# Restructured loops around the first two layer-1 units: partial unrolling on the Scalar, Vector and Tensor engines, with a named hidden-layer buffer

A Trainium2 kernel in raw Bass, reviewed for correctness before it was run.

## The reference

~~~python
import numpy as np
import jax
import jax.numpy as jnp
def _softmax(x, axis=-1):
    return jax.nn.softmax(x, axis=axis)
def _gelu(x):
    return jax.nn.gelu(x, approximate=True)
def _silu(x):
    return jax.nn.silu(x)
def _sigmoid(x):
    return jax.nn.sigmoid(x)
def _layernorm(x, axis=-1, eps=1e-05):
    m = jnp.mean(x, axis=axis, keepdims=True)
    v = jnp.var(x, axis=axis, keepdims=True)
    return (x - m) / jnp.sqrt(v + eps)
def _scatter_add(tgt, idx, src, axis=0):
    return tgt.at[idx].add(src)
def _segment_sum(src, seg, n):
    return jax.ops.segment_sum(src, seg, n)
kernel_name = 'mk_dlrm_tower_d1_rec_r8_a2825f'
def setup_inputs(seed: int=0):
    np.random.seed(seed)
    _w = jnp.asarray
    def _rec_inputs():
        import jax
        import jax.numpy as jnp
        _tk = jax.random.key(seed)
        dense_ctx = jax.random.normal(jax.random.fold_in(_tk, 190), (512, 16), jnp.float32)
        ids = jnp.stack([jax.random.randint(jax.random.fold_in(_tk, 200 + f), (512,), 0, v, jnp.int32) for f, v in enumerate([1250, 1250, 1250, 1250, 1000, 12500, 1250, 1000])], axis=1)
        tbl_0 = 0.05 * jax.random.normal(jax.random.fold_in(_tk, 500 + 0), (1250, 1024), jnp.float32)
        tbl_1 = 0.05 * jax.random.normal(jax.random.fold_in(_tk, 500 + 1), (1250, 1024), jnp.float32)
        tbl_2 = 0.05 * jax.random.normal(jax.random.fold_in(_tk, 500 + 2), (1250, 1024), jnp.float32)
        tbl_3 = 0.05 * jax.random.normal(jax.random.fold_in(_tk, 500 + 3), (1250, 1024), jnp.float32)
        tbl_4 = 0.05 * jax.random.normal(jax.random.fold_in(_tk, 500 + 4), (1000, 1024), jnp.float32)
        tbl_5 = 0.05 * jax.random.normal(jax.random.fold_in(_tk, 500 + 5), (12500, 1024), jnp.float32)
        tbl_6 = 0.05 * jax.random.normal(jax.random.fold_in(_tk, 500 + 6), (1250, 1024), jnp.float32)
        tbl_7 = 0.05 * jax.random.normal(jax.random.fold_in(_tk, 500 + 7), (1000, 1024), jnp.float32)
        _rk = jax.random.fold_in(_tk, 7)
        W_top1 = 0.0310087 * jax.random.normal(jax.random.fold_in(_tk, 801), (1040, 512), jnp.float32)
        W_top2 = 0.0441942 * jax.random.normal(jax.random.fold_in(_tk, 802), (512, 256), jnp.float32)
        W_top3 = 0.0625 * jax.random.normal(jax.random.fold_in(_tk, 803), (256, 1), jnp.float32)
        b_top1 = jnp.zeros((512,), jnp.float32)
        b_top2 = jnp.zeros((256,), jnp.float32)
        return (dense_ctx, ids, tbl_0, tbl_1, tbl_2, tbl_3, tbl_4, tbl_5, tbl_6, tbl_7, W_top1, b_top1, W_top2, b_top2, W_top3)
    dense_ctx, ids, tbl_0, tbl_1, tbl_2, tbl_3, tbl_4, tbl_5, tbl_6, tbl_7, W_top1, b_top1, W_top2, b_top2, W_top3 = _rec_inputs()
    def _L0_rec_setup():
        import jax, jax.numpy as jnp
        import numpy as np
        B, F, H = (1024, 8, 1024)
        def _linear_params(key, fan_in, fan_out):
            kw, kb = jax.random.split(key)
            w = jax.random.normal(kw, (fan_in, fan_out), dtype=jnp.float32) * 0.02
            b = jax.random.normal(kb, (fan_out,), dtype=jnp.float32) * 0.02
            return (w, b)
        key = jax.random.key(seed)
        ks = jax.random.split(key, 7)
        field_vectors = jax.random.normal(ks[0], (B, F, H), dtype=jnp.float32)
        Wn1, bn1 = _linear_params(ks[1], H, H)
        Wn2, bn2 = _linear_params(ks[2], H, H)
        Wa1, ba1 = _linear_params(ks[3], 2 * H, H)
        Wa2, ba2 = _linear_params(ks[4], H, H)
        Wo1, bo1 = _linear_params(ks[5], 2 * H, H)
        Wo2, bo2 = _linear_params(ks[6], H, H)
        not_idx = jnp.array([2, 3], dtype=jnp.int64)
        and_pairs = jnp.array([[0, 1], [2, 3]], dtype=jnp.int64)
        or_pairs = jnp.array([[4, 5]], dtype=jnp.int64)
        return {'field_vectors': field_vectors, 'Wn1': Wn1, 'bn1': bn1, 'Wn2': Wn2, 'bn2': bn2, 'Wa1': Wa1, 'ba1': ba1, 'Wa2': Wa2, 'ba2': ba2, 'Wo1': Wo1, 'bo1': bo1, 'Wo2': Wo2, 'bo2': bo2, 'not_idx': not_idx, 'and_pairs': and_pairs, 'or_pairs': or_pairs}
    _L0_rec_all = _L0_rec_setup()
    _L0_rec_in = {k: v for k, v in _L0_rec_all.items() if k in ('Wn1', 'bn1', 'Wn2', 'bn2', 'Wa1', 'ba1', 'Wa2', 'ba2', 'Wo1', 'bo1', 'Wo2', 'bo2', 'not_idx', 'and_pairs', 'or_pairs')}
    del _L0_rec_all
    return {'dense_ctx': dense_ctx, 'ids': ids, 'tbl_0': tbl_0, 'tbl_1': tbl_1, 'tbl_2': tbl_2, 'tbl_3': tbl_3, 'tbl_4': tbl_4, 'tbl_5': tbl_5, 'tbl_6': tbl_6, 'tbl_7': tbl_7, 'W_top1': W_top1, 'b_top1': b_top1, 'W_top2': W_top2, 'b_top2': b_top2, 'W_top3': W_top3, 'L0_rec_Wn1': _L0_rec_in['Wn1'], 'L0_rec_bn1': _L0_rec_in['bn1'], 'L0_rec_Wn2': _L0_rec_in['Wn2'], 'L0_rec_bn2': _L0_rec_in['bn2'], 'L0_rec_Wa1': _L0_rec_in['Wa1'], 'L0_rec_ba1': _L0_rec_in['ba1'], 'L0_rec_Wa2': _L0_rec_in['Wa2'], 'L0_rec_ba2': _L0_rec_in['ba2'], 'L0_rec_Wo1': _L0_rec_in['Wo1'], 'L0_rec_bo1': _L0_rec_in['bo1'], 'L0_rec_Wo2': _L0_rec_in['Wo2'], 'L0_rec_bo2': _L0_rec_in['bo2'], 'L0_rec_not_idx': _L0_rec_in['not_idx'], 'L0_rec_and_pairs': _L0_rec_in['and_pairs'], 'L0_rec_or_pairs': _L0_rec_in['or_pairs']}
def reference(dense_ctx, ids, tbl_0, tbl_1, tbl_2, tbl_3, tbl_4, tbl_5, tbl_6, tbl_7, W_top1, b_top1, W_top2, b_top2, W_top3, L0_rec_Wn1, L0_rec_bn1, L0_rec_Wn2, L0_rec_bn2, L0_rec_Wa1, L0_rec_ba1, L0_rec_Wa2, L0_rec_ba2, L0_rec_Wo1, L0_rec_bo1, L0_rec_Wo2, L0_rec_bo2, L0_rec_not_idx, L0_rec_and_pairs, L0_rec_or_pairs):
    import jax
    import jax.numpy as jnp
    def _L0_rec_ref(field_vectors, Wn1, bn1, Wn2, bn2, Wa1, ba1, Wa2, ba2, Wo1, bo1, Wo2, bo2, not_idx, and_pairs, or_pairs):
        import jax, jax.numpy as jnp
        import numpy as np
        B, F, H = (1024, 8, 1024)
        def _linear_params(key, fan_in, fan_out):
            kw, kb = jax.random.split(key)
            w = jax.random.normal(kw, (fan_in, fan_out), dtype=jnp.float32) * 0.02
            b = jax.random.normal(kb, (fan_out,), dtype=jnp.float32) * 0.02
            return (w, b)
        num_fields = field_vectors.shape[1]
        x_not = jnp.take(field_vectors, not_idx, axis=1)
        t = jnp.tanh(jax.nn.relu(x_not @ Wn1 + bn1) @ Wn2 + bn2)
        iv = field_vectors.at[:, not_idx, :].set(t)
        def pair_fuse(pairs, W1, b1, W2, b2):
            v = jnp.concatenate([jnp.take(iv, pairs[:, 0], axis=1), jnp.take(iv, pairs[:, 1], axis=1)], axis=-1)
            return jax.nn.relu(v @ W1 + b1) @ W2 + b2
        and_out = pair_fuse(and_pairs, Wa1, ba1, Wa2, ba2)
        or_out = pair_fuse(or_pairs, Wo1, bo1, Wo2, bo2)
        processed = jnp.zeros((num_fields,), dtype=field_vectors.dtype).at[and_pairs.reshape(-1)].set(1.0).at[or_pairs.reshape(-1)].set(1.0)
        remaining = 1.0 - processed
        sum_res = and_out.sum(axis=1) + or_out.sum(axis=1) + jnp.einsum('bfh,f->bh', iv, remaining)
        count = and_pairs.shape[0] + or_pairs.shape[0] + remaining.sum()
        return sum_res / count
    e = jnp.stack([tbl_0[ids[:, 0]], tbl_1[ids[:, 1]], tbl_2[ids[:, 2]], tbl_3[ids[:, 3]], tbl_4[ids[:, 4]], tbl_5[ids[:, 5]], tbl_6[ids[:, 6]], tbl_7[ids[:, 7]]], axis=1)
    z = _L0_rec_ref(e, L0_rec_Wn1, L0_rec_bn1, L0_rec_Wn2, L0_rec_bn2, L0_rec_Wa1, L0_rec_ba1, L0_rec_Wa2, L0_rec_ba2, L0_rec_Wo1, L0_rec_bo1, L0_rec_Wo2, L0_rec_bo2, L0_rec_not_idx, L0_rec_and_pairs, L0_rec_or_pairs)
    z = z.reshape(z.shape[0], -1)
    h = jnp.concatenate([z, dense_ctx], axis=1)
    h = jnp.maximum(h @ W_top1 + b_top1, 0.0)
    h = jnp.maximum(h @ W_top2 + b_top2, 0.0)
    y = h @ W_top3
    return y
_drawn_inputs = setup_inputs
def setup_inputs(seed=0):
    import zlib
    import numpy as np
    out = dict(_drawn_inputs(seed))
    spreads = {'b_top1': (0.0, 0.1), 'b_top2': (0.0, 0.1)}
    factors = {'tbl_0': 4.332,
     'tbl_1': 4.528,
     'tbl_2': 8.0,
     'tbl_3': 8.0,
     'tbl_4': 4.766,
     'tbl_5': 4.729,
     'L0_rec_Wn1': 8.0,
     'L0_rec_bn1': 8.0,
     'L0_rec_Wn2': 8.0,
     'L0_rec_bn2': 8.0,
     'L0_rec_Wa1': 2.948,
     'L0_rec_ba1': 3.815,
     'L0_rec_Wo1': 3.554,
     'L0_rec_bo1': 7.943,
     'L0_rec_Wo2': 2.855}
    for name, (base, spread) in spreads.items():
        noise = np.random.default_rng([zlib.crc32(name.encode()), seed]).standard_normal(out[name].shape)
        drawn = base * np.exp(spread * noise) if base else spread * noise
        out[name] = jnp.asarray(drawn.astype(out[name].dtype))
    for name, factor in factors.items():
        out[name] = (out[name] * factor).astype(out[name].dtype)
    return out
~~~

## The kernel before

This version passed the check below.

~~~python
from contextlib import ExitStack
import concourse.bass as bass
from concourse import mybir
FP32 = mybir.dt.float32
FP32R = mybir.dt.float32r
INT32 = mybir.dt.int32
ALU = mybir.AluOpType
ACT = mybir.ActivationFunctionType
AX = mybir.AxisListType
P = 128
B = 512
F = 8
H = 1024
KT = H // P
Q = 4
QC = H // Q
GROUPS = B // 32
BT = B // P
D1, D2, DENSE = 512, 256, 16
SLOTS = 8
PAIR_SLOTS = SLOTS - 2
STAGE = 4
BUFS = 5
SLOT_BUF = [0, 3, 4, 3, 2, 4, 2, 4]
T0_BUF, T1_BUF, AND_BUF, OR_BUF, Z_BUF, TOP_BUF = 0, 1, 3, 2, 4, 0
UNIT_WEIGHTS = [0, 0, 1, 1, 2, 3, 2, 3, 4, 5, 6, 7]
UNITS = len(UNIT_WEIGHTS)
UNIT_FILLS = [1, 2, 3, None, 4, 5, None, 6, 7, None, None, None]
FILL_NEEDS = [0, 0, 0, 2, 4, 5, 7, 8]
TOP1_PIECES = D1 // P
PIECES = UNITS * KT + TOP1_PIECES + 1
WEIGHT_BLOCKS = 8 * KT + TOP1_PIECES + 1
NOT_EV, AND0_EV, AND1_EV, OR_EV, FINAL_EV = 4 * KT, 5 * KT, 6 * KT, 7 * KT, 8 * KT
BN1, BN2, BA1, BO1, BA2, BO2, BT1, BT2, W3 = 0, 8, 16, 24, 32, 40, 48, 52, 54
COLS = 56
C_ROW4, C_ROW, C_FIELD, C_BUF, C_IDENT = 0, 8, 16, 24, 32
CONSTS = C_IDENT + P
def dlrm_tower(nc, table, ids_by_group, ids_by_tile, picks, weights, cols, consts, dense_t, w_dense, out, zero_row):
    table_quarters = table.rearrange("v (q c) -> (v q) c", q=Q)
    with ExitStack() as ctx:
        def sb(name, shape, dt):
            return ctx.enter_context(nc.sbuf_tensor(name, shape, dt))
        def sem(name):
            return ctx.enter_context(nc.semaphore(name))
        X = sb("X", [P, BUFS, 2, KT, B], FP32R)
        V = sb("V", [P, KT, B], FP32)
        w_raw = sb("w_raw", [P, 2, KT * P], FP32)
        W = sb("W", [P, 2, 2, KT, P], FP32R)
        gathered = sb("gathered", [P, STAGE, QC], FP32)
        turned = sb("turned", [P, 2, KT, 32], FP32)
        ident = sb("ident", [P, P], FP32R)
        col = sb("col", [P, COLS], FP32)
        rows = sb("rows", [P, SLOTS, GROUPS], INT32)
        rows_rest = sb("rows_rest", [P, BT, F], INT32)
        tab = sb("tab", [P, 8], INT32)
        inv = sb("inv", [P, 1], FP32)
        final_bias = sb("final_bias", [P, KT], FP32)
        PS = ctx.enter_context(nc.psum_tensor("PS", [P, KT, B], FP32))
        Vf = V[:, :, :].rearrange("p k b -> p (k b)")
        turned_f = turned[:, :, :, :].rearrange("p e k b -> p e (k b)")
        W_f = W[:, :, :, :, :].rearrange("p r s k m -> p r s (k m)")
        at = [0]
        def scratch(n):
            at[0] += n
            return Vf[:, at[0] - n:at[0]]
        cst = scratch(CONSTS)
        ids_g = scratch(GROUPS * F)
        ids_t = scratch(BT * F)
        pick_i = scratch(SLOTS)
        pick_f = scratch(SLOTS)
        idf = scratch(GROUPS * F)
        row4 = scratch(GROUPS * F)
        prod0 = scratch(GROUPS * F)
        prods = scratch((SLOTS - 1) * GROUPS * F)
        rows_f = scratch(SLOTS * GROUPS)
        hot = scratch(SLOTS * F)
        idtf = scratch(BT * F)
        in_pair = scratch(F)
        rest = scratch(F)
        is_not = scratch(F)
        wx = scratch(F)
        tmp8 = scratch(F)
        both = scratch(2 * PAIR_SLOTS * F)
        sel = scratch(2 * PAIR_SLOTS)
        buf_f = scratch(PAIR_SLOTS)
        buf_d = scratch(PAIR_SLOTS)
        wt_prod = scratch(2 * F)
        wt = scratch(2)
        same = scratch(1)
        cnt = scratch(1)
        dense_sb = Vf[0:DENSE, 0:B]
        w_dense_sb = Vf[0:DENSE, B:B + D1]
        h2 = [Vf[:, 2 * B + B * k:3 * B + B * k] for k in range(D2 // P)]
        y_sb = Vf[0:1, 4 * B:5 * B]
        ids_in, consts_in, cols_in, dense_in, out_done = (
            sem(n) for n in ("ids_in", "consts_in", "cols_in", "dense_in", "out_done"))
        chain = sem("chain")
        rows0_ready, rows_ready, rest_rows_ready, tab_ready, setup_done = (
            sem(n) for n in ("rows0_ready", "rows_ready", "rest_rows_ready", "tab_ready", "setup_done"))
        raw_in = [sem(f"raw_in{r}") for r in range(2)]
        w_hi, w_lo = sem("w_hi"), sem("w_lo")
        piece_done = sem("piece_done")
        gather_in = [sem(f"gather_in{r}") for r in range(STAGE)]
        x_turned, x_hi, x_lo = sem("x_turned"), sem("x_hi"), sem("x_lo")
        relu_ready, sum_ready = sem("relu_ready"), sem("sum_ready")
        full_out = sem("full_out")
        ev_hi, ev_lo = sem("ev_hi"), sem("ev_lo")
        rest_in = [sem(f"rest_in{b}") for b in range(BT)]
        rest_used = sem("rest_used")
        top2_done, h2_ready, y_done, y_ready = (sem(n) for n in ("top2_done", "h2_ready", "y_done", "y_ready"))
        block = ctx.enter_context(nc.Block())
        @block.sync
        def _(sp):
            sp.dma_start(pick_i.bitcast(INT32), picks.partition_broadcast(P)).then_inc(ids_in, 16)
            for q in range(Q):
                sp.dma_start(ids_g[32 * q:32 * q + 32, :].bitcast(INT32), ids_by_group).then_inc(ids_in, 16)
            def load_piece(block_index, slot):
                return sp.dma_start(w_raw[:, slot, :],
                                    weights[bass.ds(block_index, 1), :, :].rearrange("o p c -> p (o c)"))\
                    .then_inc(raw_in[slot], 16)
            load_piece(0, 0)
            load_piece(1, 1)
            for u in range(UNITS):
                with sp.Fori(1 if u == 0 else 0, KT // 2) as i:
                    for r in range(2):
                        sp.wait_ge(w_lo, i * 2 + (KT * u + r - 1))
                        load_piece(i * 2 + (KT * UNIT_WEIGHTS[u] + r), r)
            for n in range(TOP1_PIECES + 1):
                sp.wait_ge(w_lo, UNITS * KT + n - 1)
                load_piece(8 * KT + n, n % 2)
                if n == 1:
                    sp.wait_ge(rest_used, 1)
                    sp.dma_start(dense_sb, dense_t).then_inc(dense_in, 16)
                    sp.dma_start(w_dense_sb, w_dense).then_inc(dense_in, 16)
            sp.wait_ge(y_ready, 1)
            sp.dma_start(out.rearrange("b o -> o b"), y_sb).then_inc(out_done, 16)
            sp.wait_ge(out_done, 16)
        @block.gpsimd
        def _(pool):
            for s in range(SLOTS):
                if s == 0:
                    pool.wait_ge(rows0_ready, 1)
                if s == 1:
                    pool.wait_ge(rows_ready, 1)
                for g in range(GROUPS):
                    c = s * GROUPS + g
                    if c >= STAGE:
                        pool.wait_ge(x_turned, c - STAGE + 1)
                    pool.indirect_dma_start(
                        gathered[:, c % STAGE, :], None, table_quarters,
                        bass.IndirectOffsetOnAxis(ap=rows[:, s, g:g + 1], axis=0),
                    ).then_inc(gather_in[c % STAGE], 16)
            pool.wait_ge(rest_rows_ready, 1)
            pool.wait_ge(ev_lo, AND1_EV)
            for f in range(F):
                for b in range(BT):
                    if f:
                        pool.wait_ge(rest_in[b], 16 * f)
                    pool.indirect_dma_start(
                        Vf[:, H * b:H * (b + 1)], None, table,
                        bass.IndirectOffsetOnAxis(ap=rows_rest[:, b, f:f + 1], axis=0),
                        compute_op=ALU.add if f else ALU.bypass,
                    ).then_inc(rest_in[b], 16)
        @block.scalar
        def _(act):
            act.dma_start(cst, consts).then_inc(consts_in, 16)
            act.dma_start(ids_t.bitcast(INT32), ids_by_tile).then_inc(consts_in, 16)
            act.dma_start(col[:, :], cols).then_inc(cols_in, 16)
            def split_hi(piece, slot, raw_count, done):
                act.wait_ge(raw_in[slot], raw_count)
                if done is not None:
                    act.wait_ge(piece_done, done)
                nc.scalar.activation(W_f[:, slot, 0, :], w_raw[:, slot, :], ACT.Copy).then_inc(w_hi, 1)
            def fill_hi(s, g, e):
                act.wait_ge(x_turned, g + (s * GROUPS + 1))
                nc.scalar.activation(X[:, SLOT_BUF[s], 0, :, bass.ds(g * 32, 32)], turned[:, e, :, :],
                                     ACT.Copy).then_inc(x_hi, 1)
            def evacuate(bank, piece_count, func, bias, scale, buf, tile, full_count):
                act.wait_ge(piece_done, piece_count)
                psum = PS[:, bass.ds(bank, 1), :].rearrange("p o b -> p (o b)")
                hi = X[:, buf, 0, bass.ds(tile, 1), :].rearrange("p o b -> p (o b)")
                nc.scalar.activation(psum, psum, func, bias=bias, scale=scale).then_inc(full_out, 1)
                act.wait_ge(full_out, full_count)
                nc.scalar.activation(hi, psum, ACT.Copy).then_inc(ev_hi, 1)
            split_hi(0, 0, 16, None)
            with act.Fori(0, GROUPS // 2) as i:
                for e in range(2):
                    fill_hi(0, i * 2 + e, e)
            act.wait_ge(cols_in, 16)
            act.wait_ge(setup_done, 1)
            for u in range(UNITS):
                fill = UNIT_FILLS[u]
                if fill is not None and FILL_NEEDS[fill]:
                    act.wait_ge(piece_done, KT * FILL_NEEDS[fill])
                with act.Fori(0, KT // 2) as i:
                    for r in range(2):
                        m = i * 2 + r
                        piece = i * 2 + (KT * u + r)
                        nxt = (r + 1) % 2
                        split_hi(piece + 1, nxt, i * 16 + 16 * (KT * u // 2 + 1 + r), piece)
                        if fill is not None:
                            for e in range(2):
                                fill_hi(fill, i * 4 + (2 * r + e), e)
                        if u in (0, 1):
                            evacuate(m, piece + 1, ACT.Relu, col[:, bass.ds(m + BN1, 1)], 1.0, 1 + u, m, m + (KT * u + 1))
                        elif u in (2, 3):
                            evacuate(m, piece + 1, ACT.Tanh, col[:, bass.ds(m + BN2, 1)], 1.0, u - 2, m, m + (KT * u + 1))
                        elif u == 7:
                            psum = PS[:, bass.ds(m, 1), :].rearrange("p o b -> p (o b)")
                            act.wait_ge(piece_done, piece + 1)
                            nc.scalar.activation(psum, psum, ACT.Relu, bias=col[:, bass.ds(m + BA1, 1)])\
                                .then_inc(relu_ready, 1)
                            act.wait_ge(sum_ready, m + 1)
                            nc.scalar.activation(X[:, AND_BUF, 0, bass.ds(m, 1), :].rearrange("p o b -> p (o b)"),
                                                 V[:, bass.ds(m, 1), :].rearrange("p o b -> p (o b)"),
                                                 ACT.Copy).then_inc(ev_hi, 1)
                        elif u == 9:
                            evacuate(m, piece + 1, ACT.Relu, col[:, bass.ds(m + BO1, 1)], 1.0, OR_BUF, m, m + (4 * KT + 1))
                        elif u == 11:
                            evacuate(m, piece + 1, ACT.Identity, final_bias[:, bass.ds(m, 1)], inv[:, 0:1],
                                     Z_BUF, m, m + (5 * KT + 1))
            base = UNITS * KT
            for n in range(TOP1_PIECES):
                split_hi(base + n + 1, (n + 1) % 2, 16 * ((base + n + 1) // 2 + 1), base + n)
                evacuate(n, base + n + 1, ACT.Relu, col[:, BT1 + n:BT1 + n + 1], 1.0, TOP_BUF, n,
                         6 * KT + n + 1)
            for n in range(D2 // P):
                act.wait_ge(top2_done, n + 1)
                nc.scalar.activation(h2[n], PS[:, 4 + n, :], ACT.Relu, bias=col[:, BT2 + n:BT2 + n + 1])\
                    .then_inc(h2_ready, 1)
            act.wait_ge(y_done, 1)
            nc.scalar.activation(y_sb, PS[0:1, 6, :], ACT.Copy).then_inc(y_ready, 1)
        @block.vector
        def _(dve):
            links = [0]
            def link(ins):
                links[0] += 1
                ins.then_inc(chain, 1)
                dve.wait_ge(chain, links[0])
            V_ = nc.vector
            gf = "p (g f) -> p g f"
            sf = "p (s f) -> p s f"
            field_of = cst[:, C_FIELD:C_FIELD + F]
            dve.wait_ge(ids_in, 16 * (1 + Q))
            dve.wait_ge(consts_in, 32)
            V_.tensor_copy(pick_f, pick_i.bitcast(INT32))
            link(V_.tensor_copy(idf, ids_g.bitcast(INT32)))
            V_.tensor_tensor(hot.rearrange(sf, f=F), pick_f.unsqueeze(2).broadcast_to([P, SLOTS, F]),
                             field_of.unsqueeze(1).broadcast_to([P, SLOTS, F]), ALU.is_equal)
            link(V_.scalar_tensor_tensor(out=row4.rearrange(gf, f=F), in0=idf.rearrange(gf, f=F), scalar=float(Q),
                                         in1=cst[:, C_ROW4:C_ROW4 + F].unsqueeze(1).broadcast_to([P, GROUPS, F]),
                                         op0=ALU.mult, op1=ALU.add))
            link(V_.tensor_tensor(prod0.rearrange(gf, f=F), row4.rearrange(gf, f=F),
                                  hot[:, 0:F].unsqueeze(1).broadcast_to([P, GROUPS, F]), ALU.mult))
            link(V_.tensor_reduce(rows_f[:, 0:GROUPS], prod0.rearrange(gf, f=F), AX.X, ALU.add))
            V_.tensor_copy(rows[:, 0, :], rows_f[:, 0:GROUPS]).then_inc(rows0_ready, 1)
            hot1 = hot.rearrange(sf, f=F)
            for s in range(1, SLOTS):
                part = prods[:, (s - 1) * GROUPS * F:s * GROUPS * F].rearrange(gf, f=F)
                last = V_.tensor_tensor(part, row4.rearrange(gf, f=F),
                                        hot1[:, s, :].unsqueeze(1).broadcast_to([P, GROUPS, F]), ALU.mult)
            link(last)
            link(V_.tensor_reduce(rows_f[:, GROUPS:], prods.rearrange("p (n f) -> p n f", f=F), AX.X, ALU.add))
            V_.tensor_copy(rows[:, 1:SLOTS, :].rearrange("p s g -> p (s g)"), rows_f[:, GROUPS:])\
                .then_inc(rows_ready, 1)
            def weights_and_buffers():
                V_.tensor_copy(idtf, ids_t.bitcast(INT32))
                V_.tensor_copy(ident[:, :], cst[:, C_IDENT:C_IDENT + P])
                V_.tensor_reduce(in_pair, hot[:, 2 * F:].rearrange("p (s f) -> p f s", f=F), AX.X, ALU.max)
                link(V_.tensor_tensor(is_not, hot[:, 0:F], hot[:, F:2 * F], ALU.max))
                link(V_.tensor_scalar(rest, in_pair, -1.0, 1.0, ALU.mult, ALU.add))
                V_.tensor_reduce(cnt, rest, AX.X, ALU.add)
                link(V_.tensor_tensor(tmp8, rest, is_not, ALU.mult))
                link(V_.tensor_tensor(wx, rest, tmp8, ALU.subtract))
                link(V_.tensor_scalar(cnt, cnt, 1.0, float(PAIR_SLOTS // 2), ALU.mult, ALU.add))
                link(V_.reciprocal(inv[:, :], cnt))
                bf = "p (b f) -> p b f"
                r3 = idtf.rearrange(bf, f=F)
                link(V_.tensor_tensor(r3, r3, cst[:, C_ROW:C_ROW + F].unsqueeze(1).broadcast_to([P, BT, F]), ALU.add))
                link(V_.scalar_tensor_tensor(out=r3, in0=r3, scalar=-float(zero_row),
                                             in1=wx.unsqueeze(1).broadcast_to([P, BT, F]),
                                             op0=ALU.add, op1=ALU.mult))
                V_.tensor_scalar(rows_rest[:, :, :], r3, 1.0, float(zero_row), ALU.mult, ALU.add)\
                    .then_inc(rest_rows_ready, 1)
                for j in range(2):
                    last = V_.tensor_tensor(
                        both[:, j * PAIR_SLOTS * F:(j + 1) * PAIR_SLOTS * F].rearrange(sf, f=F),
                        hot1[:, 2:, :], hot1[:, j, :].unsqueeze(1).broadcast_to([P, PAIR_SLOTS, F]), ALU.mult)
                    last = V_.tensor_tensor(wt_prod[:, j * F:(j + 1) * F], hot1[:, j, :], rest, ALU.mult)
                link(V_.tensor_tensor(tmp8, hot1[:, 0, :], hot1[:, 1, :], ALU.mult))
                V_.tensor_reduce(sel, both.rearrange("p (n f) -> p n f", f=F), AX.X, ALU.add)
                V_.tensor_reduce(wt, wt_prod.rearrange("p (n f) -> p n f", f=F), AX.X, ALU.add)
                link(V_.tensor_reduce(same, tmp8, AX.X, ALU.add))
                link(V_.tensor_scalar(same, same, -1.0, 1.0, ALU.mult, ALU.add))
                link(V_.tensor_tensor(wt[:, 0:1], wt[:, 0:1], same, ALU.mult))
                link(V_.tensor_copy(buf_f, cst[:, C_BUF:C_BUF + PAIR_SLOTS]))
                for j, t_buf in enumerate((T0_BUF, T1_BUF)):
                    link(V_.tensor_scalar(buf_d, buf_f, -1.0, float(t_buf), ALU.mult, ALU.add))
                    link(V_.tensor_tensor(buf_d, buf_d, sel[:, j * PAIR_SLOTS:(j + 1) * PAIR_SLOTS], ALU.mult))
                    link(V_.tensor_tensor(buf_f, buf_f, buf_d, ALU.add))
                V_.tensor_copy(tab[:, 0:PAIR_SLOTS], buf_f)
                V_.tensor_copy(tab[:, PAIR_SLOTS:PAIR_SLOTS + 2], wt).then_inc(tab_ready, 1)
                dve.wait_ge(cols_in, 16)
                link(V_.scalar_tensor_tensor(out=final_bias[:, :], in0=col[:, BA2:BA2 + KT], scalar=2.0,
                                             in1=col[:, BO2:BO2 + KT], op0=ALU.mult, op1=ALU.add))
                V_.tensor_scalar(final_bias[:, :], final_bias[:, :], inv[:, 0:1], None, ALU.mult)\
                    .then_inc(setup_done, 1)
            def turn(s, g, stage, count, e):
                dve.wait_ge(gather_in[stage], count)
                V_.transpose(turned_f[:, e, :], gathered[:, stage, :]).then_inc(x_turned, 1)
            def fill_lo(s, g, e):
                dve.wait_ge(x_hi, g + (s * GROUPS + 1))
                sl = bass.ds(g * 32, 32)
                V_.tensor_tensor(X[:, SLOT_BUF[s], 1, :, sl], turned[:, e, :, :],
                                 X[:, SLOT_BUF[s], 0, :, sl].bitcast(FP32), ALU.subtract).then_inc(x_lo, 1)
            def split_lo(slot, count):
                dve.wait_ge(w_hi, count)
                V_.tensor_tensor(W_f[:, slot, 1, :], w_raw[:, slot, :], W_f[:, slot, 0, :].bitcast(FP32),
                                 ALU.subtract).then_inc(w_lo, 1)
            def evacuate_lo(bank, hi_count, buf, tile):
                dve.wait_ge(ev_hi, hi_count)
                V_.tensor_tensor(X[:, buf, 1, bass.ds(tile, 1), :].rearrange("p o b -> p (o b)"),
                                 PS[:, bass.ds(bank, 1), :].rearrange("p o b -> p (o b)"),
                                 X[:, buf, 0, bass.ds(tile, 1), :].rearrange("p o b -> p (o b)").bitcast(FP32),
                                 ALU.subtract).then_inc(ev_lo, 1)
            split_lo(0, 1)
            with dve.Fori(0, GROUPS // STAGE) as i:
                for r in range(2):
                    dve.wait_ge(x_lo, i * 4 + 2 * r)
                    for e in range(2):
                        turn(0, i * 4 + (2 * r + e), 2 * r + e, i * 16 + 16, e)
                    for e in range(2):
                        fill_lo(0, i * 4 + (2 * r + e), e)
            weights_and_buffers()
            out_buf = {0: 1, 1: 2, 2: T0_BUF, 3: T1_BUF, 9: OR_BUF, 11: Z_BUF}
            hi_before = {0: 0, 1: KT, 2: 2 * KT, 3: 3 * KT, 7: 4 * KT, 9: 5 * KT, 11: 6 * KT}
            for u in range(UNITS):
                fill = UNIT_FILLS[u]
                with dve.Fori(0, KT // 2) as i:
                    for r in range(2):
                        m = i * 2 + r
                        piece = i * 2 + (KT * u + r)
                        if fill is not None:
                            dve.wait_ge(x_lo, i * 4 + (fill * GROUPS + 2 * r))
                            for e in range(2):
                                turn(fill, None, 2 * r + e, i * 16 + (fill * GROUPS // STAGE + 1) * 16, e)
                        split_lo((r + 1) % 2, piece + 2)
                        if fill is not None:
                            for e in range(2):
                                fill_lo(fill, i * 4 + (2 * r + e), e)
                        psum = PS[:, bass.ds(m, 1), :].rearrange("p o b -> p (o b)")
                        v_m = V[:, bass.ds(m, 1), :].rearrange("p o b -> p (o b)")
                        if u == 5:
                            dve.wait_ge(piece_done, piece + 1)
                            V_.tensor_scalar(v_m, psum, col[:, bass.ds(m + BA1, 1)], 0.0, ALU.add, ALU.max)\
                                .then_inc(ev_lo, 1)
                        elif u == 7:
                            dve.wait_ge(relu_ready, m + 1)
                            V_.tensor_tensor(v_m, psum, v_m, ALU.add).then_inc(sum_ready, 1)
                            hi = X[:, AND_BUF, 0, bass.ds(m, 1), :].rearrange("p o b -> p (o b)")
                            dve.wait_ge(ev_hi, m + (hi_before[u] + 1))
                            V_.tensor_tensor(X[:, AND_BUF, 1, bass.ds(m, 1), :].rearrange("p o b -> p (o b)"),
                                             v_m, hi.bitcast(FP32), ALU.subtract).then_inc(ev_lo, 1)
                        elif u in out_buf:
                            evacuate_lo(m, m + (hi_before[u] + 1), out_buf[u], m)
            base = UNITS * KT
            for n in range(TOP1_PIECES):
                split_lo((n + 1) % 2, base + n + 2)
                evacuate_lo(n, 7 * KT + n + 1, TOP_BUF, n)
        @block.tensor
        def _(pe):
            def product(bank, slot, x, k_tiles, start, stop, w_of=lambda s, k: (s, k)):
                for k in range(k_tiles):
                    for n, (ws, xs) in enumerate(((0, 0), (0, 1), (1, 0))):
                        last = nc.tensor.matmul(PS[:, bank, :], w_of(slot, ws, k), x(xs, k),
                                                start=start and k == 0 and n == 0,
                                                stop=stop and k == k_tiles - 1 and n == 2)
                return last
            def w_piece(slot, ws, k):
                return W[:, slot, ws, k, :]
            def unit(first_piece, x, start, stop, bank_free):
                for m in range(KT):
                    pe.wait_ge(w_lo, first_piece + (m + 1))
                    if bank_free is not None and start:
                        pe.wait_ge(ev_lo, bank_free + (m + 1))
                    product(m, m % 2, x, KT, start, stop, w_piece).then_inc(piece_done, 1)
            with pe.Fori(0, 2) as layer:
                for j in range(2):
                    pe.wait_ge(x_lo, GROUPS * (j + 1))
                    pe.wait_ge(ev_lo, layer * (KT * (j + 1)))
                    buf = layer if j == 0 else layer * -1 + 3
                    for m in range(KT):
                        pe.wait_ge(w_lo, layer * (2 * KT) + (KT * j + m + 1))
                        if j == 0:
                            pe.wait_ge(ev_lo, layer * (KT + m + 1))
                        else:
                            pe.wait_ge(ev_lo, layer * (2 * KT) + (m + 1))
                        product(m, m % 2, lambda xs, k, b=buf: X[:, bass.ds(b, 1), xs, k, :].rearrange(
                            "p o b -> p (o b)"), KT, True, True, w_piece).then_inc(piece_done, 1)
            pe.wait_ge(tab_ready, 1)
            pe.wait_ge(ev_lo, NOT_EV)
            with pe.Fori(0, 3) as g:
                for half in range(2):
                    pe.wait_ge(x_lo, g * (2 * GROUPS) + GROUPS * (3 + half))
                    buf = pe.value_load(tab[0:1, bass.ds(g * 2 + half, 1)], min_val=0, max_val=BUFS - 1)
                    unit(g * (2 * KT) + (4 + half) * KT,
                         lambda xs, k, b=buf: X[:, bass.ds(b, 1), xs, k, :].rearrange("p o b -> p (o b)"),
                         half == 0, half == 1, g * KT + 3 * KT)
            pe.wait_ge(ev_lo, AND1_EV)
            unit(10 * KT, lambda xs, k: X[:, AND_BUF, xs, k, :], True, False, OR_EV - KT)
            for b in range(BT):
                pe.wait_ge(rest_in[b], 16 * F)
            for m in range(KT):
                for b in range(BT):
                    last = nc.tensor.matmul(PS[:, m, P * b:P * (b + 1)], Vf[:, H * b + P * m:H * b + P * (m + 1)],
                                            ident[:, :].bitcast(FP32), start=False, stop=False)
            last.then_inc(rest_used, 1)
            for j, t_buf in enumerate((T0_BUF, T1_BUF)):
                weight = pe.value_load(tab[0:1, PAIR_SLOTS + j:PAIR_SLOTS + j + 1], min_val=0, max_val=1)
                with pe.If(weight > 0):
                    for m in range(KT):
                        for xs in range(2):
                            nc.tensor.matmul(PS[:, m, :], ident[:, :], X[:, t_buf, xs, m, :], start=False, stop=False)
            pe.wait_ge(ev_lo, OR_EV)
            unit(11 * KT, lambda xs, k: X[:, OR_BUF, xs, k, :], False, True, None)
            pe.wait_ge(dense_in, 32)
            for m in range(TOP1_PIECES):
                pe.wait_ge(ev_lo, OR_EV + m + 1)
                nc.tensor.matmul(PS[:, m, :], w_dense_sb[:, P * m:P * (m + 1)], dense_sb, start=True, stop=False)
            pe.wait_ge(ev_lo, FINAL_EV)
            for m in range(TOP1_PIECES):
                pe.wait_ge(w_lo, UNITS * KT + m + 1)
                product(m, m % 2, lambda xs, k: X[:, Z_BUF, xs, k, :], KT, False, True, w_piece)\
                    .then_inc(piece_done, 1)
            pe.wait_ge(w_lo, PIECES)
            pe.wait_ge(ev_lo, FINAL_EV + TOP1_PIECES)
            w2 = W_f[:, 0, :, :].rearrange("p s (k m c) -> p s k m c", k=D1 // P, m=D2 // P)
            for m in range(D2 // P):
                product(4 + m, 0, lambda xs, k: X[:, TOP_BUF, xs, k, :], D1 // P, True, True,
                        lambda slot, ws, k, m=m: w2[:, ws, k, m, :]).then_inc(top2_done, 1)
            for k in range(D2 // P):
                pe.wait_ge(h2_ready, k + 1)
                last = nc.tensor.matmul(PS[0:1, 6, :], col[:, W3 + k:W3 + k + 1], h2[k],
                                        start=k == 0, stop=k == D2 // P - 1)
            last.then_inc(y_done, 1)
def kernel(**inputs):
    import numpy as np
    import concourse.bacc as bacc
    from concourse.bass_utils import run_bass_kernel_spmd
    a = {k: np.asarray(v) for k, v in inputs.items()}
    tables = [a[f"tbl_{f}"] for f in range(F)]
    starts = np.cumsum([0] + [t.shape[0] for t in tables])
    zero_row = int(starts[-1])
    def rows_plain(w):
        return w.reshape(KT, P, -1).transpose(1, 0, 2)
    def rows_field(w):
        return w.reshape(Q, KT, 32, -1).transpose(0, 2, 1, 3).reshape(P, KT, -1)
    def cut(w):
        return w.reshape(P, KT, -1, P).transpose(2, 0, 1, 3).reshape(-1, P, KT * P)
    def cut_field(w):
        return w.reshape(P, KT, Q, KT, 32).transpose(3, 0, 1, 2, 4).reshape(KT, P, KT * P)
    wa1, wo1 = a["L0_rec_Wa1"], a["L0_rec_Wo1"]
    blocks = [
        cut(rows_field(a["L0_rec_Wn1"])), cut_field(rows_plain(a["L0_rec_Wn2"])),
        cut(rows_field(wa1[:H])), cut(rows_field(wa1[H:])), cut(rows_field(wo1[:H])), cut(rows_field(wo1[H:])),
        cut(rows_plain(a["L0_rec_Wa2"])), cut(rows_plain(a["L0_rec_Wo2"])), cut(rows_plain(a["W_top1"][:H])),
        a["W_top2"].reshape(D1 // P, P, D2).transpose(1, 0, 2).reshape(1, P, -1),
    ]
    def column(v):
        return v.reshape(-1, P).T
    bn2 = a["L0_rec_bn2"].reshape(Q, KT, 32).transpose(0, 2, 1).reshape(P, KT)
    cols = [column(a["L0_rec_bn1"]), bn2, column(a["L0_rec_ba1"]), column(a["L0_rec_bo1"]),
            column(a["L0_rec_ba2"]), column(a["L0_rec_bo2"]), column(a["b_top1"]), column(a["b_top2"]),
            column(a["W_top3"])]
    consts = np.zeros((P, CONSTS), np.float32)
    consts[:, C_ROW4:C_ROW4 + F] = Q * starts[None, :F] + np.arange(P)[:, None] // 32
    consts[:, C_ROW:C_ROW + F] = starts[None, :F]
    consts[:, C_FIELD:C_FIELD + F] = np.arange(F)
    consts[:, C_BUF:C_BUF + PAIR_SLOTS] = SLOT_BUF[2:]
    consts[:, C_IDENT:] = np.eye(P)
    ids = a["ids"]
    arrays = {
        "table": np.concatenate([*tables, np.zeros((1, H), np.float32)]),
        "ids_by_group": ids.reshape(GROUPS, 32, F).transpose(1, 0, 2).reshape(32, GROUPS * F),
        "ids_by_tile": ids.reshape(BT, P, F).transpose(1, 0, 2).reshape(P, BT * F),
        "picks": np.concatenate([a["L0_rec_not_idx"].reshape(-1), a["L0_rec_and_pairs"].reshape(-1),
                                 a["L0_rec_or_pairs"].reshape(-1)]),
        "weights": np.concatenate(blocks),
        "cols": np.concatenate(cols, axis=1),
        "consts": consts,
        "dense_t": a["dense_ctx"].T,
        "w_dense": a["W_top1"][H:],
    }
    nc = bacc.Bacc("TRN2", target_bir_lowering=False, num_devices=1)
    args = []
    for name, x in arrays.items():
        arrays[name] = x = np.ascontiguousarray(x)
        args.append(nc.dram_tensor(name, x.shape, mybir.dt.from_np(x.dtype), kind="ExternalInput").ap())
    out = nc.dram_tensor("out", (B, 1), FP32, kind="ExternalOutput").ap()
    dlrm_tower(nc, *args, out, zero_row)
    result = run_bass_kernel_spmd(nc, [arrays], core_ids=[0])
    return result.results[0]["out"]
~~~

## The change

The change unrolls the first work unit on the Scalar and Vector engines, and the Vector engine's first fill loop, so that their waits and addresses are constants instead of register values. On the Tensor engine the combined two-layer loop is split. The two first-layer products use fixed slot buffers, and the two second-layer products share a short two-trip loop through the existing `unit` helper. The hidden-activation buffers get a name, `H_BUF`, in place of bare numbers, and waits for zero are dropped.

~~~diff
--- before.py
+++ after.py
@@ -21,9 +21,9 @@
 PAIR_SLOTS = SLOTS - 2
 STAGE = 4
 BUFS = 5
 SLOT_BUF = [0, 3, 4, 3, 2, 4, 2, 4]
-T0_BUF, T1_BUF, AND_BUF, OR_BUF, Z_BUF, TOP_BUF = 0, 1, 3, 2, 4, 0
+H_BUF, T0_BUF, T1_BUF, AND_BUF, OR_BUF, Z_BUF, TOP_BUF = 1, 0, 1, 3, 2, 4, 0
 UNIT_WEIGHTS = [0, 0, 1, 1, 2, 3, 2, 3, 4, 5, 6, 7]
 UNITS = len(UNIT_WEIGHTS)
 UNIT_FILLS = [1, 2, 3, None, 4, 5, None, 6, 7, None, None, None]
 FILL_NEEDS = [0, 0, 0, 2, 4, 5, 7, 8]
@@ -107,8 +107,14 @@
         ev_hi, ev_lo = sem("ev_hi"), sem("ev_lo")
         rest_in = [sem(f"rest_in{b}") for b in range(BT)]
         rest_used = sem("rest_used")
         top2_done, h2_ready, y_done, y_ready = (sem(n) for n in ("top2_done", "h2_ready", "y_done", "y_ready"))
+        def tile_pairs(eng, u):
+            if u == 0:
+                yield from range(KT // 2)
+            else:
+                with eng.Fori(0, KT // 2) as i:
+                    yield i
         block = ctx.enter_context(nc.Block())
         @block.sync
         def _(sp):
             sp.dma_start(pick_i.bitcast(INT32), picks.partition_broadcast(P)).then_inc(ids_in, 16)
@@ -167,9 +173,9 @@
             act.dma_start(ids_t.bitcast(INT32), ids_by_tile).then_inc(consts_in, 16)
             act.dma_start(col[:, :], cols).then_inc(cols_in, 16)
             def split_hi(piece, slot, raw_count, done):
                 act.wait_ge(raw_in[slot], raw_count)
-                if done is not None:
+                if not (isinstance(done, int) and done == 0):
                     act.wait_ge(piece_done, done)
                 nc.scalar.activation(W_f[:, slot, 0, :], w_raw[:, slot, :], ACT.Copy).then_inc(w_hi, 1)
             def fill_hi(s, g, e):
                 act.wait_ge(x_turned, g + (s * GROUPS + 1))
@@ -181,9 +187,9 @@
                 hi = X[:, buf, 0, bass.ds(tile, 1), :].rearrange("p o b -> p (o b)")
                 nc.scalar.activation(psum, psum, func, bias=bias, scale=scale).then_inc(full_out, 1)
                 act.wait_ge(full_out, full_count)
                 nc.scalar.activation(hi, psum, ACT.Copy).then_inc(ev_hi, 1)
-            split_hi(0, 0, 16, None)
+            split_hi(0, 0, 16, 0)
             with act.Fori(0, GROUPS // 2) as i:
                 for e in range(2):
                     fill_hi(0, i * 2 + e, e)
             act.wait_ge(cols_in, 16)
@@ -191,9 +197,9 @@
             for u in range(UNITS):
                 fill = UNIT_FILLS[u]
                 if fill is not None and FILL_NEEDS[fill]:
                     act.wait_ge(piece_done, KT * FILL_NEEDS[fill])
-                with act.Fori(0, KT // 2) as i:
+                for i in tile_pairs(act, u):
                     for r in range(2):
                         m = i * 2 + r
                         piece = i * 2 + (KT * u + r)
                         nxt = (r + 1) % 2
@@ -201,11 +207,12 @@
                         if fill is not None:
                             for e in range(2):
                                 fill_hi(fill, i * 4 + (2 * r + e), e)
                         if u in (0, 1):
-                            evacuate(m, piece + 1, ACT.Relu, col[:, bass.ds(m + BN1, 1)], 1.0, 1 + u, m, m + (KT * u + 1))
+                            evacuate(m, piece + 1, ACT.Relu, col[:, bass.ds(m + BN1, 1)], 1.0, H_BUF + u, m, m + (KT * u + 1))
                         elif u in (2, 3):
-                            evacuate(m, piece + 1, ACT.Tanh, col[:, bass.ds(m + BN2, 1)], 1.0, u - 2, m, m + (KT * u + 1))
+                            evacuate(m, piece + 1, ACT.Tanh, col[:, bass.ds(m + BN2, 1)], 1.0, T0_BUF + u - 2, m,
+                                     m + (KT * u + 1))
                         elif u == 7:
                             psum = PS[:, bass.ds(m, 1), :].rearrange("p o b -> p (o b)")
                             act.wait_ge(piece_done, piece + 1)
                             nc.scalar.activation(psum, psum, ACT.Relu, bias=col[:, bass.ds(m + BA1, 1)])\
@@ -323,21 +330,22 @@
                                  PS[:, bass.ds(bank, 1), :].rearrange("p o b -> p (o b)"),
                                  X[:, buf, 0, bass.ds(tile, 1), :].rearrange("p o b -> p (o b)").bitcast(FP32),
                                  ALU.subtract).then_inc(ev_lo, 1)
             split_lo(0, 1)
-            with dve.Fori(0, GROUPS // STAGE) as i:
+            for i in range(GROUPS // STAGE):
                 for r in range(2):
-                    dve.wait_ge(x_lo, i * 4 + 2 * r)
+                    if i or r:
+                        dve.wait_ge(x_lo, i * 4 + 2 * r)
                     for e in range(2):
                         turn(0, i * 4 + (2 * r + e), 2 * r + e, i * 16 + 16, e)
                     for e in range(2):
                         fill_lo(0, i * 4 + (2 * r + e), e)
             weights_and_buffers()
-            out_buf = {0: 1, 1: 2, 2: T0_BUF, 3: T1_BUF, 9: OR_BUF, 11: Z_BUF}
+            out_buf = {0: H_BUF, 1: H_BUF + 1, 2: T0_BUF, 3: T1_BUF, 9: OR_BUF, 11: Z_BUF}
             hi_before = {0: 0, 1: KT, 2: 2 * KT, 3: 3 * KT, 7: 4 * KT, 9: 5 * KT, 11: 6 * KT}
             for u in range(UNITS):
                 fill = UNIT_FILLS[u]
-                with dve.Fori(0, KT // 2) as i:
+                for i in tile_pairs(dve, u):
                     for r in range(2):
                         m = i * 2 + r
                         piece = i * 2 + (KT * u + r)
                         if fill is not None:
@@ -383,21 +391,15 @@
                     pe.wait_ge(w_lo, first_piece + (m + 1))
                     if bank_free is not None and start:
                         pe.wait_ge(ev_lo, bank_free + (m + 1))
                     product(m, m % 2, x, KT, start, stop, w_piece).then_inc(piece_done, 1)
-            with pe.Fori(0, 2) as layer:
-                for j in range(2):
-                    pe.wait_ge(x_lo, GROUPS * (j + 1))
-                    pe.wait_ge(ev_lo, layer * (KT * (j + 1)))
-                    buf = layer if j == 0 else layer * -1 + 3
-                    for m in range(KT):
-                        pe.wait_ge(w_lo, layer * (2 * KT) + (KT * j + m + 1))
-                        if j == 0:
-                            pe.wait_ge(ev_lo, layer * (KT + m + 1))
-                        else:
-                            pe.wait_ge(ev_lo, layer * (2 * KT) + (m + 1))
-                        product(m, m % 2, lambda xs, k, b=buf: X[:, bass.ds(b, 1), xs, k, :].rearrange(
-                            "p o b -> p (o b)"), KT, True, True, w_piece).then_inc(piece_done, 1)
+            for j in range(2):
+                pe.wait_ge(x_lo, GROUPS * (j + 1))
+                unit(KT * j, lambda xs, k: X[:, SLOT_BUF[j], xs, k, :], True, True, 0 if j else None)
+            with pe.Fori(0, 2) as j:
+                pe.wait_ge(ev_lo, j * KT + KT)
+                unit(j * KT + 2 * KT, lambda xs, k: X[:, bass.ds(j + H_BUF, 1), xs, k, :].rearrange("p o b -> p (o b)"),
+                     True, True, j * KT + KT)
             pe.wait_ge(tab_ready, 1)
             pe.wait_ge(ev_lo, NOT_EV)
             with pe.Fori(0, 3) as g:
                 for half in range(2):
~~~

## The check

The check is the build for the chip, then a run in the instruction-level simulator with its race detector on. The run must end, and the outputs must be finite and agree with the reference within bounds. The ways it can end:

A. it passes
B. a data race: two accesses to the same memory (SBUF, PSUM or DRAM) that nothing orders, a PSUM bank conflict among them
C. a semaphore race: a wait that different increments can meet, or an increment or clear that is not ordered with a wait and can change what the wait sees
D. deadlock or hang: instructions wait on each other for ever, whether the build finds the cycle, the simulator stops, or the run times out
E. NaN or inf turns up in an output or on the way
F. wrong values: finite, but they differ from the reference by more than the check allows
G. a read of memory that was never written or still holds another tile's data, or an access out of bounds
H. the build refuses the kernel: no space, an operand or instruction that the hardware rules do not allow, or a check of the builder such as low-precision accumulation
I. the chip stops the program with an error

## The review, before the run

**Tensor engine, counts old against new.** This is the riskiest rewrite, because four units were re-expressed.
- Unit 0: `unit(KT * j, ..., 0 if j else None)` with j=0 waits `x_lo` 16 and `w_lo` 1..8, with no bank wait. The old waits on `ev_lo` were for 0.
- Unit 1: it waits `x_lo` 32 and `w_lo` 9..16. `bank_free` is 0, which is not None, so it waits `ev_lo >= m + 1`. The old `layer * (2 * KT) + (m + 1)` at layer 0 gave the same.
- Unit 2 (first `Fori` trip): it waits `ev_lo` 8, then `w_lo` 17..24 and `ev_lo` 9+m. The old values were 8 and `KT + m + 1`.
- Unit 3 (second trip): it waits `ev_lo` 16, then `w_lo` 25..32 and `ev_lo` 17+m. The old values were 16 and 17+m.

`piece_done` still rises once per tile, 32 in all. The later three-trip loop still starts at piece `(4 + half) * KT`.

**Operands.** The old buffer sequence was 0, 3, 1, 2. The new one is `SLOT_BUF[0]`=0, `SLOT_BUF[1]`=3, then `j + H_BUF` = 1, 2. The lambdas bind `j` late, but `unit` consumes them before `j` changes. The register form `first_piece + (m + 1)` was already used by the pair loop.

**Dropped `x_lo` waits in the second layer.** Units 2 and 3 read buffers 1 and 2, which the evacuations wrote. `ev_lo` covers both halves, because `evacuate_lo` waits `ev_hi`. The fill during unit 2 goes to buffer 3 behind `piece_done >= 16`. Buffer 2 is refilled in unit 4 behind `piece_done >= 32`. Both are safe.

**Hidden and T buffers.** `H_BUF + u` gives 1 and 2, and `T0_BUF + u - 2` gives 0 and 1, as before. Unit 3 overwrites buffer 1 only after `piece_done >= 25`, when unit 2's reads are finished. `out_buf` on the Vector side names the same buffers.

**`tile_pairs`.** For u=0 it yields 0..3. Otherwise it yields the loop value once inside the `with`, and the `for` resumes the generator right after the body. `Fori` therefore closes before the next unit is emitted. Exactly one body is traced per loop.

**Unit 0 with integers, Scalar engine.**
- `split_hi(piece + 1, ...)` waits `raw_in[1]` for 16(i+1) and `raw_in[0]` for 16(i+2). These match pieces 2i+1 and 2i+2.
- The skipped wait is `done == 0` only. Piece 1 is the first write to slot 1, so nothing needs protecting.
- Piece 2 still waits `piece_done >= 1` before it reuses slot 0.
- A register `done` fails `isinstance(done, int)` and still waits. `split_hi(0, 0, 16, 0)` replaces the None call with the same effect.

**Unit 0 with integers, Vector engine.**
- `turn` waits 16i+80 on each stage, which is the fifth and later gather there.
- `x_lo` waits are 16+4i+2r, `w_hi` waits are piece+2, and evacuation waits `ev_hi >= m + 1`. All are unchanged numbers.

**First fill unrolled.** Only the wait for 0 is skipped, at i=r=0. Each reuse of `turned` still waits `x_lo` at 4i+2r, so the earlier `fill_lo` has finished. That `fill_lo` waited `x_hi`, so the Scalar engine's read has finished too. The gather reuse in the Pool queue still follows `x_turned`.

**PSUM.** The in-place activation is followed by `full_out`, then `ev_hi`, then the Vector read, then `ev_lo`, and only then the next `start=True` on that bank. No two engines meet on one bank.

**Build.** `bass.ds` with plain integers already occurs in `evacuate(n, ...)` and `load_piece(0, 0)`. Static X slices as the moving operand already occur with `AND_BUF`. Shapes and dtypes are the same.

**Numerics.** The three-product split, accumulation order and start/stop flags are identical.

**Least trusted place.** It is the two-trip `with pe.Fori(0, 2) as j` loop, which builds `bass.ds(j + H_BUF, 1)` afresh for each of 192 matmuls. Address expressions of this kind were already lowered in the old loop, and the index range 1..2 is within the five buffers.

Chances: A 94%, B 1%, C 1%, D 1%, E 0.5%, F 0.5%, G 0.5%, H 1%, I 0.5%.

Forecast: A

## The result

The version passed the check.

## Which parts matter

Each of these was run through the same check:

- the change without its part at lines 327 to 335 (from `with dve.Fori(0, GROUPS // STAGE) as i:`) of the kernel before: passed the check
- the change without its part at lines 339 to 399 (from `with dve.Fori(0, KT // 2) as i:`) of the kernel before: passed the check

## Why

The version passed. On recounting, each re-expressed wait has the value it had before, or is a wait for zero that was dropped, or is one of the `x_lo` waits for 16 and 32 that the old loop repeated for units 2 and 3 after units 0 and 1 had already met them.

**Tensor engine, units 0 and 1.** `unit(KT * j, ..., True, True, 0 if j else None)` relies on the test `if bank_free is not None and start`.
- For j=0 there is no bank wait.
- For j=1, `bank_free` is 0, which is not None, so tile m waits `ev_lo >= m + 1`. The old expression gave the same at layer 0.

A plain 0 for both trips would have hung (not run). Unit 0's first tile would wait for `ev_lo >= 1` ahead of its own `product`. That increment comes from `evacuate_lo`, which needs `ev_hi`. The Scalar engine raises `ev_hi` only after `piece_done >= 1`, which is raised by the product standing behind the wait.

**Tensor engine, units 2 and 3.** The two-trip loop has first piece `j * KT + 2 * KT`, which is 16 then 24. Its bank base is `j * KT + KT`, which is 8 then 16.
- Tile m of unit 2 waits `ev_lo >= 9 + m`, meaning unit 1's evacuation of bank m.
- Tile m of unit 3 waits `ev_lo >= 17 + m`, meaning unit 2's evacuation of that bank.
- The loop-top wait `ev_lo >= 8`, then 16, makes the whole hidden buffer ready before it is read.

With a bank base one KT higher, unit 2 would wait for its own evacuation and never start (not run).

**Buffers.** `SLOT_BUF[0]` and `SLOT_BUF[1]` are 0 and 3. `j + H_BUF` is 1 and 2. That is the old order 0, 3, 1, 2. Buffer 1 holds the first hidden layer and later `T1_BUF`. Unit 3 writes it only after `piece_done >= 25`, and unit 2's reads end at 24. The lambda over `SLOT_BUF[j]` is used inside `unit` in the same Python trip. If lambdas had been collected and called later, both would read whatever `j` then held (not run).

**`tile_pairs`.** For u=0 the generator yields 0 to 3. For every other u it yields the loop value once, with the `with` still open. The consuming `for` has no `break`, so the generator resumes and closes `Fori` before the next unit is traced.

**Dropped zero waits.** In `split_hi`, `done` is the integer 0 only for pieces 0 and 1, the first writes to the two weight slots. Piece 2 still waits `piece_done >= 1` before reusing slot 0. A plain `if done` would have put a register expression to a truth test (not run). In the Vector fill, `if i or r` drops only the first wait. The next pair waits `x_lo >= 2`, so both earlier `fill_lo` reads of `turned` are done. Each `fill_lo` itself waited `x_hi`, so the Scalar read is done as well.

**The runs with a part left out.** Putting back the Vector engine's first `Fori` and the old `out_buf` line passed. Putting back the Vector unit loop together with the old two-layer Tensor loop also passed. In these two runs the old pieces therefore worked beside the new ones, which agrees with the semaphore counts being compatible.

The second run put two pieces back at once, so the runs do not separate the Vector unit loop from the Tensor rewrite. No run left out the Scalar part. Whether an integer wait for zero would be refused, and so whether the guards are needed, is not run. Speed is not shown.

## On a chip

The pass does not show timing, or whether the longer unrolled code costs instruction fetches. The Trainium skill, "PSUM — Partial Sum Buffer", says the hardware does not arbitrate when two engines meet on one bank and quadrant, so a chip run depends on waits such as those on `piece_done`, `ev_hi` and `ev_lo` in the code. No chip run is shown.

## The review in hindsight

The forecast was right. The deciding step was the unit-by-unit comparison of old and new wait values on the Tensor engine, above all the remark "`bank_free` is 0, which is not None". That is the one place where a falsy number had to behave differently from a missing one.

The review also closed the buffer reuse with numbers, in "only after `piece_done >= 25`". It identified the single integer value that `split_hi` now skips. It checked that `tile_pairs` closes its loop before the next unit. Its numbers hold on recounting: 16i+80 for `turn`, 16(i+1) and 16(i+2) for `raw_in`, and 192 matmuls in the loop body.

It named the two-trip loop as the place of least trust and put it at low risk. The full run bears that out. The run that restored the old Tensor loop also passed, but it does not contain the new one and so does not test it. No real flaw shows.

## What to carry to other kernels

When a loop over units is split or partly unrolled, write the old and new value of each wait side by side for each unit, including the zero cases. Check that an optional base of 0 is told apart from None, because here that decides whether a bank wait is emitted. Follow each reused buffer from its last read to its next write by the semaphore count between them. Equal semaphore values are not enough by themselves: check also the operands, their order, and any wait above zero that was dropped, such as the second layer's `x_lo` waits here. The two runs with a part left out show only that those two mixes of old and new code passed.
